# A change to a kernel

A Trainium2 kernel in raw Bass. Each change is traced through the code before it is run; then its result is given, and at the end why.

## The inputs

From the reference program:

~~~python
kernel_name = 'mk_xattn_seq_d4_seqx_r8_3c2079'
~~~

The reference program's inputs, by name, type and shape:

~~~text
x: float32 [8, 128, 256]
ctx_2048: float32 [8, 128, 256]
mask_Bx1xSxS2_ff0: float32 [8, 1, 128, 128]
mask_1x1xSxS2_fc1: float32 [1, 1, 128, 128]
mask_Bx1xSxS2_ff1: float32 [8, 1, 128, 128]
L0_xattn_Wqkv0: float32 [3072, 128]
L0_xattn_Wqkv1: float32 [3072, 128]
L0_xattn_Winj0: float32 [3072, 128]
L0_xattn_Winj1: float32 [3072, 128]
L0_xattn_Wo: float32 [128, 1024]
L0_xattn_bo: float32 [128]
L0_xattn_r_w_bias: float32 [16, 64]
L1_xattn_Wq: float32 [256, 256]
L1_xattn_bq: float32 [256]
L1_xattn_Wk: float32 [256, 64]
L1_xattn_bk: float32 [64]
L1_xattn_Wv: float32 [256, 64]
L1_xattn_bv: float32 [64]
L1_xattn_Wo: float32 [256, 256]
L1_xattn_bo: float32 [256]
L1_xattn_gamma: float32 [256]
L1_xattn_beta: float32 [256]
L2_xattn_ln1_scale: float32 [256]
L2_xattn_ln1_offset: float32 [256]
L2_xattn_wq1: float32 [256, 2048]
L2_xattn_bq1: float32 [2048]
L2_xattn_wk1: float32 [256, 2048]
L2_xattn_bk1: float32 [2048]
L2_xattn_wv1: float32 [256, 2048]
L2_xattn_bv1: float32 [2048]
L2_xattn_wo1: float32 [2048, 256]
L2_xattn_bo1: float32 [256]
L2_xattn_bias_k1: float32 [1, 1, 16, 128]
L2_xattn_bias_v1: float32 [1, 1, 16, 128]
L2_xattn_ln2_scale: float32 [256]
L2_xattn_ln2_offset: float32 [256]
L2_xattn_wq2: float32 [256, 2048]
L2_xattn_bq2: float32 [2048]
L2_xattn_wk2: float32 [256, 2048]
L2_xattn_bk2: float32 [2048]
L2_xattn_wv2: float32 [256, 2048]
L2_xattn_bv2: float32 [2048]
L2_xattn_wo2: float32 [2048, 256]
L2_xattn_bo2: float32 [256]
L2_xattn_bias_k2: float32 [1, 1, 16, 128]
L2_xattn_bias_v2: float32 [1, 1, 16, 128]
L2_xattn_ln_mlp_scale: float32 [256]
L2_xattn_ln_mlp_offset: float32 [256]
L2_xattn_w_fc1: float32 [256, 1024]
L2_xattn_b_fc1: float32 [1024]
L2_xattn_w_fc2: float32 [1024, 256]
L2_xattn_b_fc2: float32 [256]
L3_xattn_ln1_s: float32 [256]
L3_xattn_ln1_b: float32 [256]
L3_xattn_w_qkv: float32 [256, 768]
L3_xattn_b_qkv: float32 [768]
L3_xattn_w_ao: float32 [256, 256]
L3_xattn_b_ao: float32 [256]
L3_xattn_ln2_s: float32 [256]
L3_xattn_ln2_b: float32 [256]
L3_xattn_w_q: float32 [256, 256]
L3_xattn_b_q: float32 [256]
L3_xattn_w_kv: float32 [256, 512]
L3_xattn_b_kv: float32 [512]
L3_xattn_w_co: float32 [256, 256]
L3_xattn_b_co: float32 [256]
L3_xattn_ln3_s: float32 [256]
L3_xattn_ln3_b: float32 [256]
L3_xattn_w1: float32 [256, 1024]
L3_xattn_b1: float32 [1024]
L3_xattn_w2: float32 [1024, 256]
L3_xattn_b2: float32 [256]
~~~

## The kernel

This version passes the check below. Parts that the changes do not touch are left out, as marked.

~~~python
from contextlib import ExitStack
import numpy as np
import concourse.bass as bass
from concourse import mybir
F32 = mybir.dt.float32
F32R = mybir.dt.float32r
ALU = mybir.AluOpType
ACT = mybir.ActivationFunctionType
AX = mybir.AxisListType
P = 128
B = 8
D = 256
KC = D // P
T = B * P
NPAIR = 8
HALF = T // 2
# ... lines 17 to 27 left out
    NCOLS += _n
class Shared:
    def __init__(self, nc, ctx, ins):
        self.nc, self.ctx, self.ins = nc, ctx, ins
# ... lines 32 to 48 stand in the diff
        self.cx = sb("ctx_small", [P, 2, D])
        self.hn = sb("normalised", [P, 4, D])
# ... lines 51 to 60 stand in the diff
        self.cols = sb("bias_cols", [P, NCOLS])
        self.eps = sb("eps", [P, 2])
        self.consts = sb("consts", [P, 128 + 128 + 16 + 8])
        self.ident = self.consts[:, 0:128]
# ... lines 65 to 67 left out
        self.acc = [ctx.enter_context(nc.psum_tensor(f"acc{i}", [P, 512], F32)) for i in range(4)]
        self.pS = [ctx.enter_context(nc.psum_tensor(f"pS{i}", [P, 512], F32)) for i in range(2)]
        self.pT = ctx.enter_context(nc.psum_tensor("pT", [P, 512], F32))
        self.pC = ctx.enter_context(nc.psum_tensor("pC", [P, 512], F32))
    def row(self, name):
        return self.rows[:, ROWS.index(name), :]
    def col(self, name):
        at, n = COLS[name]
        return self.cols[:, at:at + n]
    def counts(self, kind, **totals):
        out = []
        for name, total in totals.items():
# ... lines 80 to 82 left out
            out.append(Count(*entry))
            entry[1] += total
        return out
    def sem(self, name):
        return self.ctx.enter_context(self.nc.semaphore(name))
# ... lines 88 to 90 left out
def wait(e, count, value):
    if isinstance(count, Count):
        e.wait_ge(count.sem, count.base + value)
    else:
        e.wait_ge(count, value)
class Ring:
    def __init__(self, kinds, depth):
        self.kinds, self.depth = kinds, depth
    def before(self, n, i):
        m = n - self.depth
        if m < 0:
            if isinstance(i, int) and i == 0:
                return None
# ... lines 104 to 111 stand in the diff
        s = g.sem
        self.loaded = s("l0_inputs_loaded")
        self.consts_loaded = s("l0_consts_loaded")
        self.rest_loaded = s("l0_biases_and_context_loaded")
        self.w_loaded = s("l0_pair_weights_loaded")
# ... lines 117 to 123 stand in the diff
        self.pt0 = s("l0_probsT_half0_ready")
        self.pt1 = s("l0_probsT_half1_ready")
        self.c_full = s("l0_c_bank_full")
        self.ctx = s("l0_ctx_ready")
# ... lines 128 to 133 left out
        self.f_x = s("l0_sum_ready")
        self.f_mean = s("l0_mean_ready")
        self.f_xc = s("l0_centered_ready")
        self.f_sq = s("l0_square_ready")
        self.f_var = s("l0_var_ready")
# ... lines 139 to 150 stand in the diff
        self.PT = g.PT[:, :, :].rearrange("p n (j h l) -> p n j h l", j=2, h=2)
        self.st = g.st[:, 0:64].rearrange("p (k n i h) -> p k n i h", k=4, n=4, i=2)
        self.bo = g.col("l0_bo")
        self.eps = g.eps[:, 0:1]
    def load_inputs(self, e):
        g, ins = self.g, self.g.ins
        e.dma_start(g.wA[:, 0:self.PACK], ins["l0_w"][0]).then_inc(self.w_loaded, 16)
        e.dma_start(self.z, ins["x_dbl"].rearrange("p (b l) -> p b l", b=B)).then_inc(self.loaded, 16)
        e.dma_start(self.u, ins["ctx_dbl"].rearrange("p (b l) -> p b l", b=B)).then_inc(self.loaded, 16)
# ... lines 160 to 162 left out
        e.dma_start(g.cT[:, :, :], ins["ctxT"]).then_inc(self.rest_loaded, 16)
        e.dma_start(g.rows[:, :, :].rearrange("p r n -> p (r n)"),
                    ins["rows"].broadcast_to([P, len(ROWS) * D])).then_inc(self.rest_loaded, 16)
    def sp(self, e):
# ... lines 167 to 173 stand in the diff
        with e.Fori(1, NPAIR) as p:
            pair(p)
    @staticmethod
    def at(array, p):
# ... lines 178 to 202 stand in the diff
            elif not (isinstance(p, int) and p == 0):
                e.wait_ge((self.pt1, self.ctx)[b], 8 * p)
            for j in range(2):
                for m, src in enumerate((self.z, self.u)):
                    mm = e.matmul((g.pT, g.pC)[b % 2][:, j * P:j * P + P], src[:, b, j * P:j * P + P],
                                  self.w[:, 2, 2 * j + m, :], start=m == 0, stop=m == 1)
            mm.then_inc(self.v_full, 1)
# ... lines 210 to 218 stand in the diff
                e.wait_ge(self.norm1, 8 * p + u + 1)
                if u == 0:
                    e.wait_ge(self.v_ready, 8 * p + 7)
                if not (isinstance(p, int) and p == 0 and u == 0):
# ... lines 223 to 225 left out
            for h in range(2):
                for it in range(2):
                    mm = e.transpose(g.pT[:, (2 * h + it) * P:(2 * h + it + 1) * P],
                                     self.E[:, u % 4, it, h, jt * P:jt * P + P], g.ident)
            mm.then_inc(self.t_full, 1)
        def context(u, h, p):
            if h == 0:
# ... lines 233 to 236 left out
                if not (isinstance(p, int) and p == 0 and u == 0):
                    e.wait_ge(self.ctx, 8 * p + u)
            for j in range(2):
                mm = e.matmul(g.pC[64 * h:64 * h + 64, 0:D], self.v[:, u, j, 64 * h:64 * h + 64],
                              self.PT[:, u % 2, j, h, :], start=j == 0, stop=j == 1)
            if h == 1:
                mm.then_inc(self.c_full, 1)
# ... lines 244 to 250 left out
        def steps(slots, p, first):
            for s in slots:
                for it in range(2):
                    if s < B:
                        scores(s, it, p)
                    if s < 2:
                        project_v(4 + 2 * s + it, p)
                    if 0 <= s - 2 < B:
                        transposes(s - 2, it, p)
                    if 0 <= s - 3 < B:
# ... lines 261 to 272 stand in the diff
            project_qk(p)
            steps(range(B + 1, B + 4), p - 1, first)
            for b in range(4):
                project_v(b, p)
            steps(range(B), p, False)
        e.wait_ge(self.rest_loaded, 48)
        pair(1, True)
        with e.Fori(2, NPAIR) as p:
            pair(p, False)
        steps(range(B, B + 4), NPAIR - 1, False)
        for c in range(4):
            e.wait_ge(self.f_x, c + 1)
            if c >= 2:
                e.wait_ge(self.f_xc, c - 1)
            e.matmul(g.pS[c % 2][:, :], g.mean_mat, self.xs(c), start=True, stop=True)\
# ... lines 288 to 291 left out
    def pe_var(self, e, c):
# ... lines 293 to 296 left out
        e.matmul((g.pT, g.pC)[c % 2][:, :], g.mean_mat, g.sm[:, c % 2, :], start=True, stop=True)\
            .then_inc(self.f_var, 1)
    def xs(self, c):
        return self.g.x[:, 2 * c:2 * c + 2, :].rearrange("p b l -> p (b l)")
# ... lines 301 to 323 stand in the diff
            if not isinstance(p, int) or p > 0 or u >= 4:
                e.wait_ge(self.t_full, 16 * p + 2 * (u - 4) + 2)
                e.wait_ge((self.norm0, self.norm1)[it], 8 * p + u - 3)
            for h in range(2):
                i = e.activation(self.E[:, u % 4, it, h, :], bank[it][:, h * D:h * D + D], ACT.Exp,
                                 bias=self.st[:, 1, u % 4, it, h:h + 1],
                                 accum_out=self.st[:, 2, u % 4, it, h:h + 1])
            i.then_inc(self.s_free, 1)
        def evacuate_t(u, p):
# ... lines 333 to 339 stand in the diff
                if 0 <= s - 2 < B:
# ... lines 341 to 356 stand in the diff
                e.wait_ge(self.f_var, c - 1)
            e.activation(g.sm[:, c % 2, :], self.xs(c), ACT.Square).then_inc(self.f_sq, 1)
        for c in range(4):
            e.wait_ge(self.f_var, c + 1)
            e.activation(g.E[:, c, 0:512], (g.pT, g.pC)[c % 2][:, :], ACT.Sqrt, bias=self.eps)\
                .then_inc(self.f_sd, 1)
    def dve(self, e):
        g = self.g
        bank = g.pS
        def maxes(u, it, p):
            e.wait_ge(self.s_full, 24 * p + 8 + 2 * u + it + 1)
            e.tensor_reduce(self.st[:, 1, u % 4, it, :],
# ... lines 369 to 375 stand in the diff
            e.wait_ge(self.rec, 16 * p + 2 * u + 2)
            for h in range(2):
                i = e.tensor_scalar(self.E[:, u % 4, 1, h, :], self.E[:, u % 4, 1, h, :],
                                    self.st[:, 3, u % 4, 1, h:h + 1], None, ALU.mult)
# ... lines 380 to 384 left out
        def evacuate_c(u, p):
            e.wait_ge(self.c_full, 8 * p + u + 1)
            if not (isinstance(p, int) and p == 0 and u < 2):
# ... lines 388 to 392 left out
        def steps(slots, p):
            for s in slots:
                if s < B:
                    maxes(s, 0, p)
                if 0 <= s - 2 < B:
                    evacuate_t(s - 2, p)
                if 0 <= s - 1 < B:
                    reciprocals(s - 1, 1, p)
                    normalise(s - 1, p)
                if s < 2:
                    evacuate_v(4 + 2 * s, p)
                if s < B:
                    reciprocals(s, 0, p)
                    maxes(s, 1, p)
                if s < 2:
# ... lines 408 to 427 stand in the diff
                .then_inc(self.f_xc, 1)
        for c in range(4):
            e.wait_ge(self.f_sd, c + 1)
# ... lines 431 to 433 left out
            e.tensor_tensor(self.xs(c), self.xs(c), g.PT[:, c % 2, 0:512], ALU.mult)\
                .then_inc(self.x_done, 2)
            if c >= 1:
# ... lines 437 to 458 stand in the diff
        wait(e, s.x_ready[0], s.x_ready[1](b))
        e.bn_stats(s.bn[:, b, :], s.g.x[:, b, :]).then_inc(s.stats.sem, 1)
    for b in (2 * k, 2 * k + 1):
        wait(e, s.stats, b + 1)
        e.bn_aggr(s.mv[:, b, :], s.bn[:, b, :]).then_inc(s.aggr.sem, 1)
def row_rstd(s, e, k):
    two = slice(2 * k, 2 * k + 2)
    wait(e, s.aggr, 2 * k + 2)
    e.tensor_scalar(s.ve[:, two], s.mv[:, two, 1], s.eps, None, ALU.add).then_inc(s.veps.sem, 1)
    wait(e, s.veps, k + 1)
    e.tensor_tensor(s.rs[:, two], s.ve[:, two], s.g.eps[:, 1:2].broadcast_to([P, 2]), ALU.pow)\
        .then_inc(s.rstd.sem, 1)
class NormT:
    def __init__(self, g, name, dst, x_ready, prev, norm=None, split=False):
        self.g, self.dst, self.x_ready, self.prev, self.norm = g, dst, x_ready, prev, norm
        self.split = split
        if split:
# ... lines 476 to 483 left out
        self.eps = 1e-5
# ... lines 485 to 517 left out
    def pe(self, e):
        g = self.g
        for sem, value in self.prev:
            wait(e, sem, value)
        for b in range(B):
# ... lines 523 to 528 left out
            for c in range(KC):
                src = g.hn[:, b % 4, c * P:c * P + P] if self.norm else g.x[:, b, c * P:c * P + P]
                mm = e.transpose(self.banks[b % 2][:, c * P:c * P + P], src, g.ident)
            mm.then_inc(self.t_full.sem, 1)
    def act(self, e):
        g = self.g
        for b in range(B):
            wait(e, self.t_full, b + 1)
            bank = self.banks[b % 2]
            if self.norm:
                scale, offset = self.norm
# ... lines 540 to 550 left out
    def high(self, e, b):
        wait(e, self.done, b + 1)
        ts = slice(b * P, b * P + P)
        e.activation(self.g.split[:, 1, 0, :, ts], self.dst[:, :, ts], ACT.Copy).then_inc(self.hi.sem, 1)
# ... lines 555 to 558 left out
class SplitContext:
# ... lines 560 to 565 left out
    def act(self, e):
        g = self.g
        for sem, value in self.free:
            wait(e, sem, value)
        for c in range(KC):
            for half in range(2):
                ts = slice(half * HALF, half * HALF + HALF)
                e.activation(g.split[:, 0, 0, c, ts], g.cT[:, c, ts], ACT.Copy).then_inc(self.hi, 1)
    def dve(self, e):
        g = self.g
        for c in range(KC):
            for half in range(2):
                ts = slice(half * HALF, half * HALF + HALF)
                e.wait_ge(self.hi, 2 * c + half + 1)
                e.tensor_tensor(g.split[:, 0, 1, c, ts], g.cT[:, c, ts],
                                g.split[:, 0, 0, c, ts].bitcast(F32), ALU.subtract).then_inc(self.lo, 1)
    def drained(self):
        return [(self.lo, 4)]
class Project:
    def __init__(self, g, name, prev, w_loaded, q_src, kv_src, wq, wk, wv, bq, bk, bv, groups,
                 keys_ahead=False):
        self.g, self.prev, self.w_loaded, self.keys_ahead = g, prev, w_loaded, keys_ahead
        self.srcs, self.ws, self.bs = (kv_src, q_src), (wk, wq), (bk, bq)
        self.kv_src, self.wv, self.bv, self.groups = kv_src, wv, bv, groups
        (self.full, self.qk, self.vs, self.ones) = g.counts(
            "project", projection_in_bank=16, q_k_ready=8, v_ready=B, v_ones_set=2)
        self.qT = g.qT[:, :].rearrange("p (m t) -> p m t", m=2)
        self.kT = g.kT[:, 0:2 * T].rearrange("p (m t) -> p m t", m=2)
# ... lines 594 to 597 left out
    def project(self, e, which):
        n = 4 * which
        for m in range(2):
            for half in range(2):
                if n >= 4:
                    wait(e, self.qk, n - 3)
                for c in range(KC):
                    mm = e.matmul(self.banks[n % 4][:, :], self.ws[which][:, c, m * P:m * P + P],
                                  self.srcs[which][:, c, half * HALF:half * HALF + HALF],
                                  start=c == 0, stop=c == KC - 1)
                mm.then_inc(self.full.sem, 1)
                n += 1
    def pe(self, e):
        for sem, value in self.prev + self.w_loaded:
            wait(e, sem, value)
# ... lines 613 to 616 left out
        for b in range(B):
# ... lines 618 to 621 left out
            for c in range(KC):
                mm = e.matmul(self.banks[b % 4][:, 0:width], self.kv_src[:, c, b * P:b * P + P],
                              self.wv[:, c, :], start=c == 0, stop=c == KC - 1)
            mm.then_inc(self.full.sem, 1)
    def evacuate(self, e, which):
        n, dst = 4 * which, (self.kT, self.qT)[which]
        for m in range(2):
            for half in range(2):
                wait(e, self.full, n + 1)
                e.activation(dst[:, m, half * HALF:half * HALF + HALF], self.banks[n % 4][:, :],
                             ACT.Identity, bias=self.bs[which][:, m:m + 1]).then_inc(self.qk.sem, 1)
# ... lines 633 to 637 left out
    def dve(self, e):
        n = 64 * self.groups
        wait(e, self.ones, 2)
        for b in range(B):
            wait(e, self.full, 8 + b + 1)
            e.tensor_tensor(self.vx[:, b, 0:self.groups, 0:64],
                            self.banks[b % 4][:, 0:n].rearrange("p (g n) -> p g n", g=self.groups),
                            self.bv[:, 0:n].rearrange("p (g n) -> p g n", g=self.groups),
                            ALU.add).then_inc(self.vs.sem, 1)
    def pool(self, e):
        for sem, value in self.prev:
            wait(e, sem, value)
# ... lines 650 to 654 left out
class SmallHeads:
    def __init__(self, g, name, prev, hd, scale, multiply, masks_ready):
        self.g, self.prev, self.hd, self.scale, self.multiply = g, prev, hd, scale, multiply
# ... lines 658 to 671 left out
        self.qT = g.qT[:, :].rearrange("p (m t) -> p m t", m=2)
        self.kT = g.kT[:, 0:2 * T].rearrange("p (m t) -> p m t", m=2)
        self.vx = g.big[:, 4096:8192].rearrange("p (b g n) -> p b g n", b=B, g=4)
        self.km = g.km[:, :, :].rearrange("p n (j t) -> p n j t", j=4)
        self.sm = g.sm[:, :, :].rearrange("p n (j t) -> p n j t", j=4)
# ... lines 677 to 689 left out
        for sem, value in self.prev + self.masks_ready:
# ... lines 691 to 712 left out
    def pe(self, e):
        g = self.g
        for sem, value in self.prev:
            wait(e, sem, value)
        for s in range(self.N + 4):
# ... lines 718 to 726 left out
            if 0 <= n < self.N:
# ... lines 728 to 730 left out
                for j in range(4):
                    mm = e.transpose(self.bT[n % 2][:, j * P:j * P + P], self.E[:, n % 4, j, :],
# ... lines 733 to 735 left out
            if 0 <= n < self.N:
# ... lines 737 to 740 left out
                for j in range(4):
                    mm = e.matmul(self.bC[n % 2][:, j * P:j * P + P], self.PT[:, n % 2, j, :],
                                  self.vx[:, b, 0 if self.hd == 8 else gr, :], start=True, stop=True)
                mm.then_inc(self.c_full.sem, 1)
    def act(self, e):
        for s in range(self.N + 2):
# ... lines 747 to 752 left out
            if n < self.N:
# ... lines 754 to 756 left out
                for j in range(4):
                    i = e.activation(self.E[:, n % 4, j, :], self.sm[:, n % 4, j, :], ACT.Exp,
                                     bias=self.mn[:, n % 4, j:j + 1], scale=-1.0)
                i.then_inc(self.exp.sem, 1)
    def dve(self, e):
        g, hd = self.g, self.hd
        for sem, value in self.masks_ready:
            wait(e, sem, value)
        for s in range(self.N + 5):
            n = s
            if n < self.N:
                b = self.unit(n)[0]
                wait(e, self.s_full, n + 1)
# ... lines 770 to 782 left out
            if n >= 0:
                b, gr, _, _ = self.unit(n)
                bank = self.bC[n % 2]
# ... lines 786 to 791 left out
                src = bass.AP(tensor=bank, offset=first, ap=[[512, P], [step, 4], [1, hd]])
                e.tensor_tensor(g.v[:, b, 4 * hd * gr:4 * hd * (gr + 1)]
                                .rearrange("p (j d) -> p j d", j=4), src,
                                self.rc[:, n % 4, :].unsqueeze(2).broadcast_to([P, 4, hd]),
                                ALU.mult).then_inc(self.done.sem, 1)
    def drained(self):
        return [(self.done, self.N), (self.pt, self.N)]
class OutProject:
    def __init__(self, g, name, prev, heads, wo, bo, x_read, w_loaded):
        self.g, self.prev, self.heads, self.wo, self.bo = g, prev, heads, wo, bo
        self.x_read, self.w_loaded = x_read, w_loaded
# ... lines 803 to 816 left out
    def pe(self, e):
        g = self.g
        for sem, value in self.prev + self.w_loaded:
            wait(e, sem, value)
        for s in range(B + 1):
            if s < B:
# ... lines 823 to 825 left out
                for c in range(KC):
                    mm = e.transpose(self.bT[b % 2][:, c * P:c * P + P], g.v[:, b, c * P:c * P + P],
                                     g.ident)
                mm.then_inc(self.t_full.sem, 1)
            b = s - 1
            if b >= 0:
# ... lines 832 to 834 left out
                for c in range(KC):
                    mm = e.matmul(self.bO[b % 2][:, 0:D], g.cx[:, b % 2, c * P:c * P + P],
                                  self.wo[:, c, :], start=c == 0, stop=c == KC - 1)
                mm.then_inc(self.o_full.sem, 1)
    def act(self, e):
        g = self.g
        for b in range(B):
# ... lines 842 to 844 left out
            e.activation(g.cx[:, b % 2, :], self.bT[b % 2][:, 0:D], ACT.Copy).then_inc(self.cx.sem, 1)
# ... lines 846 to 854 left out
class NormRows:
    def __init__(self, g, name, x_ready, eps, gamma, beta):
        self.g, self.x_ready, self.eps, self.gamma, self.beta = g, x_ready, eps, gamma, beta
# ... lines 858 to 867 left out
    def dve(self, e):
        g = self.g
        for k in range(GROUPS + 1):
            if k < GROUPS:
                row_stats(self, e, k)
                for b in (2 * k, 2 * k + 1):
                    wait(e, self.aggr, b + 1)
                    e.scalar_tensor_tensor(out=g.x[:, b, :], in0=g.x[:, b, :],
                                           scalar=self.mv[:, b, 0:1], in1=self.gamma,
                                           op0=ALU.subtract, op1=ALU.mult).then_inc(self.scaled.sem, 1)
            if k >= 1:
                wait(e, self.rstd, k)
                for b in (2 * k - 2, 2 * k - 1):
                    wait(e, self.scaled, b + 1)
                    e.scalar_tensor_tensor(out=g.x[:, b, :], in0=g.x[:, b, :],
                                           scalar=self.rs[:, b:b + 1], in1=self.beta,
                                           op0=ALU.mult, op1=ALU.add).then_inc(self.x.sem, 1)
# ... lines 885 to 887 left out
class Mlp:
# ... lines 889 to 891 left out
        (self.w_loaded, self.xb, self.f_full, self.gelu, self.o_full, self.x) = g.counts(
            "mlp", weights_loaded=32, x_plus_bias_ready=B, hidden_in_bank=16,
            gelu_ready=16, output_in_bank=B, x_ready=B)
# ... lines 895 to 898 left out
    def load(self, e):
        g = self.g
        for sem, value in self.w_free:
            wait(e, sem, value)
        e.dma_start(g.w1[:, :, :], g.ins[self.ins_names[0]]).then_inc(self.w_loaded.sem, 16)
        e.dma_start(g.w2[:, :, :], g.ins[self.ins_names[1]]).then_inc(self.w_loaded.sem, 16)
# ... lines 905 to 909 left out
    def pe(self, e):
        g = self.g
        for sem, value in self.prev:
            wait(e, sem, value)
        wait(e, self.w_loaded, 32)
        n = 0
        for half in range(2):
            for f in range(8):
                if n >= 4:
                    wait(e, self.gelu, n - 3)
                for c in range(KC):
                    mm = e.matmul(g.acc[n % 4][:, :], g.w1[:, c, f * P:f * P + P],
                                  g.hT[:, c, half * HALF:half * HALF + HALF],
                                  start=c == 0, stop=c == KC - 1)
                mm.then_inc(self.f_full.sem, 1)
                n += 1
        for b in range(B):
# ... lines 927 to 929 left out
            for f in range(8):
                mm = e.matmul(self.bO[b % 4][:, 0:D], self.gT[:, f, b * P:b * P + P], g.w2[:, f, :],
                              start=f == 0, stop=f == 7)
            mm.then_inc(self.o_full.sem, 1)
    def act(self, e):
        n = 0
        for half in range(2):
            for f in range(8):
                wait(e, self.f_full, n + 1)
                e.activation(self.gT[:, f, half * HALF:half * HALF + HALF], self.g.acc[n % 4][:, :],
                             self.func, bias=self.b1[:, f:f + 1]).then_inc(self.gelu.sem, 1)
                n += 1
    def dve(self, e):
        g = self.g
        for b in range(B):
            wait(e, self.xb, b + 1)
            wait(e, self.o_full, b + 1)
            e.tensor_tensor(g.x[:, b, :], self.bO[b % 4][:, 0:D], g.x[:, b, :], ALU.add)\
# ... lines 948 to 954 stand in the diff
    def __init__(self, g, name, layer, prev, x_read, bo, w_free, wo_free):
        self.g, self.layer, self.prev, self.x_read, self.bo = g, layer, prev, x_read, bo
        self.w_free, self.wo_free = w_free, wo_free
        (self.w_loaded, self.bv_loaded, self.wo_loaded, self.bvx, self.bk, self.xb,
         self.s_full, self.s_free, self.v_full, self.v_ready, self.t_full, self.pt, self.c_full,
         self.ctx, self.acc_done, self.q_bias, self.nmax, self.rec, self.norm, self.x,
         self.w_hi, self.w_lo) = g.counts(
# ... lines 962 to 969 left out
        self.w = g.wS[:, :, :].rearrange("p k (q c n) -> p k q c n", q=3, c=KC)
        self.bias = g.wA[:, 3 * KC * D:self.PACK]
        self.wo = g.wB[:, 0:2 * D].rearrange("p (h n) -> p h n", h=2)
        self.bias_v = g.wB[:, 2 * D:2 * D + 2]
        self.qT = g.qT[:, :].rearrange("p (h t) -> p h t", h=2)
        self.kT = g.kT[:, :].rearrange("p (h b t) -> p h b t", h=2, b=B)
# ... lines 976 to 979 left out
        self.ring = Ring(["act"] * 16, 2)
    def sp(self, e):
        at = Layer0.at
        w, rows, wo = self.sources()
# ... lines 984 to 990 left out
    def load_first(self, e):
        w, rows, wo = self.sources()
        for sem, value in self.w_free:
            wait(e, sem, value)
        self.load_w(e, w[0:1].rearrange("a p n -> (a p) n"), rows[0:1])
        for sem, value in self.wo_free:
            wait(e, sem, value)
        self.load_wo(e, wo[0:1].rearrange("a p n -> (a p) n"))
    def load_w(self, e, w, rows):
        g = self.g
        e.dma_start(g.wA[:, 0:self.PACK], w).then_inc(self.w_loaded.sem, 16)
        e.dma_start(g.bv[:, :, :].rearrange("p k n -> p (k n)"), rows.broadcast_to([P, 2 * D]))\
            .then_inc(self.bv_loaded.sem, 16)
    def project(self, e, which, p=0):
        g = self.g
        if which == 0:
            wait(e, self.w_lo, 2 * p + 1)
        n = 4 * which
        for h in range(2):
            for half in range(2):
                self.claim(e, n, p)
                for i, (c, kw, ks) in enumerate(PARTS):
                    mm = e.matmul(g.pS[n % 2][:, :], self.w[:, kw, 1 - which, c, h * P:h * P + P],
                                  g.split[:, which, ks, c, half * HALF:half * HALF + HALF],
                                  start=i == 0, stop=i == len(PARTS) - 1)
                mm.then_inc(self.s_full.sem, 1)
                n += 1
    def claim(self, e, n, p):
        need = self.ring.before(n, p)
        if need is not None:
            wait(e, self.s_free, need[1])
    def evacuate(self, e, which, p=0):
        n = 4 * which
        for h in range(2):
            for half in range(2):
                wait(e, self.s_full, 16 * p + n + 1)
                bank = self.g.pS[n % 2]
# ... lines 1028 to 1036 left out
                i.then_inc(self.s_free.sem, 1)
# ... lines 1038 to 1040 left out
    def pe(self, e):
        g = self.g
        bank = g.pS
        def project_v(b, p):
# ... lines 1045 to 1048 left out
            if b == 0:
                wait(e, self.w_lo, 2 * p + 2)
            for i, (c, kw, ks) in enumerate(PARTS):
                mm = e.matmul((g.pT, g.pC)[b % 2][:, 0:D], g.split[:, 0, ks, c, b * P:b * P + P],
                              self.w[:, kw, 2, c, :], start=i == 0, stop=i == len(PARTS) - 1)
            mm.then_inc(self.v_full.sem, 1)
        def scores(u, p):
            self.claim(e, 8 + u, p)
            if u == 0:
                wait(e, self.s_free, 16 * p + 8)
                wait(e, self.bk, 2 * p + 2)
            for h in range(2):
                mm = e.matmul(bank[u % 2][:, h * (P + 1):(h + 1) * (P + 1)],
                              self.qT[:, h, u * P:u * P + P], self.kT[:, h, u, :],
                              start=True, stop=True)
            mm.then_inc(self.s_full.sem, 1)
        def transposes(u, p):
# ... lines 1066 to 1070 left out
            for h in range(2):
                mm = e.transpose(g.pT[:, h * P:h * P + P], self.E[:, u % 4, h, 0:P], g.ident)
            mm.then_inc(self.t_full.sem, 1)
        def context(u, p):
# ... lines 1075 to 1079 left out
            for h in range(2):
                mm = e.matmul(g.pC[:, h * P:h * P + P], g.v[:, u, h * P:h * P + P],
                              self.PT[:, u % 2, h, :], start=True, stop=True)
            mm.then_inc(self.c_full.sem, 1)
        def output(u, p, first):
# ... lines 1085 to 1087 left out
            for h in range(2):
                mm = e.matmul(g.acc[u // 2][:, (u % 2) * D:(u % 2) * D + D],
# ... lines 1090 to 1092 left out
            mm.then_inc(self.acc_done.sem, 1)
        def steps(slots, p, first):
            for s in slots:
                if s < B:
                    scores(s, p)
                if s < 3:
                    project_v(2 + 2 * s, p)
                    project_v(3 + 2 * s, p)
                if 0 <= s - 2 < B:
                    transposes(s - 2, p)
                if 0 <= s - 3 < B:
                    context(s - 3, p)
                if 0 <= s - 4 < B:
                    output(s - 4, p, first)
        for sem, value in self.prev:
            wait(e, sem, value)
# ... lines 1109 to 1112 left out
        def pair(p, first):
            steps(range(B, B + 1), p - 1, first)
            self.project(e, 0, p)
            self.project(e, 1, p)
            steps(range(B + 1, B + 4), p - 1, first)
            for b in range(2):
                project_v(b, p)
            steps(range(B), p, False)
# ... lines 1121 to 1124 left out
    def act(self, e):
        g = self.g
        bank = g.pS
        def exps(u, p):
# ... lines 1129 to 1136 left out
            i.then_inc(self.s_free.sem, 1)
        def evacuate_t(u, p):
            wait(e, self.t_full, 8 * p + u + 1)
            e.activation(self.PT[:, u % 2], g.pT[:, 0:D].rearrange("p (h t) -> p h t", h=2),
                         ACT.Copy).then_inc(self.pt.sem, 1)
        def steps(slots, p):
            for s in slots:
                if s < B:
                    exps(s, p)
                if 0 <= s - 2 < B:
                    evacuate_t(s - 2, p)
# ... lines 1148 to 1156 left out
    def dve(self, e):
        g = self.g
        bank = g.pS
# ... lines 1160 to 1188 left out
        def steps(slots, p, more):
            for s in slots:
                if s < B:
                    maxes(s, p)
                if s < 3:
                    evacuate_v(2 + 2 * s, p)
                if 0 <= s - 1 < B:
                    normalise(s - 1, p)
                if s < 3:
                    evacuate_v(3 + 2 * s, p)
                if 0 <= s - 3 < B:
                    evacuate_c(s - 3, p)
                if more and s == 5:
                    wait(e, self.w_loaded, 16 * (p + 2))
                    self.high(e, 0, 2 * KC * D)
                if more and s == 6:
                    self.high(e, 2 * KC * D, 3 * KC * D)
        def pair(p, more):
            for b in range(2):
                evacuate_v(b, p)
            steps(range(B), p, more)
# ... lines 1210 to 1223 left out
        for sem, value in self.prev:
# ... lines 1225 to 1298 left out
        for sem, value in self.free:
            wait(e, sem, value)
        for dst, src in self.loads:
# ... lines 1302 to 1309 left out
        self.g, self.loaded, self.free = g, loaded, free
        self.sem = g.sem(f"{name}_amask_ready")
    def pool(self, e):
        for sem, value in self.loaded + self.free:
# ... lines 1314 to 1321 left out
def plan(g, stop):
# ... lines 1323 to 1341 left out
    split = SplitContext(g, [(l0.acc_done, 64), (l0.f_x, 4)])
# ... lines 1343 to 1407 left out
        for sem, value in self.prev:
# ... lines 1409 to 1441 left out
def layout(a):
# ... lines 1443 to 1450 left out
    rwb = f["L0_xattn_r_w_bias"].reshape(NPAIR, P, 1)
# ... lines 1452 to 1454 left out
    flat = lambda w: w.reshape(P, -1)
# ... lines 1456 to 1460 left out
    w, wo, rows = [], [], []
    for i in "12":
# ... lines 1463 to 1465 left out
        bias = np.stack([n(k).reshape(NPAIR, 2, P) for k in ("bq", "bk", "bias_k")])
        w.append(np.concatenate([m, bias.transpose(1, 3, 0, 2).reshape(NPAIR, P, 6)], axis=2))
# ... lines 1468 to 1483 left out
    rows = {"l1_bv": np.concatenate([f["L1_xattn_bv"], np.zeros(D - 64, np.float32)]),
# ... lines 1485 to 1493 left out
        np.eye(P, dtype=np.float32), np.full((P, P), 1.0 / P, np.float32),
# ... lines 1495 to 1507 left out
~~~

## The check

Each version is built for the chip and then run in the instruction-level simulator with its race detector on. The run must end, and the outputs must be finite and agree with the reference within bounds. A version can fail by a data race, a semaphore race, a deadlock, NaN or inf, wrong values, a read of memory that it has not written, or a refusal by the build. The simulator fills memory that was never written with NaN and refuses most reads of bytes that still belong to an earlier tile.

## Change 1, to the kernel above

~~~diff
--- before.py
+++ after.py
@@ -32,17 +32,26 @@
         self.shared = {}
         def sb(name, shape, dtype=F32):
             return ctx.enter_context(nc.sbuf_tensor(name, shape, dtype))
-        with nc.sbuf_tensor("big", [P, 8192], F32) as big:
-            self.big = big
-        self.split = sb("split_sources", [P, 2, 2, KC, T], F32R)
+        def alias(parts, size, name, shape):
+            with ExitStack() as inner:
+                out = [inner.enter_context(nc.sbuf_tensor(n, dims, F32)) for n, dims in parts]
+            out.append(sb(name, shape, F32R))
+            if size > int(np.prod(shape[1:])):
+                sb(name + "_rest", [P, size - int(np.prod(shape[1:]))])
+            return out
+        self.big, self.split = alias([("big", [P, 8192])], 8192, "split_sources", [P, 2, 2, KC, T])
+        self.w2, self.wC, self.kz_hi = alias([("w_fc2", [P, 8, D]), ("weights_c", [P, 2048])], 4096,
+                                             "l0_keys_high", [P, 4096])
+        self.sm, self.km, self.bv, self.kz_lo = alias(
+            [("masked_scores", [P, 4, 512]), ("masked_keys", [P, 3, 512]),
+             ("value_bias_rows", [P, 2, D])], 4096, "l0_keys_low", [P, 4096])
+        self.qT, self.kT, self.q_parts = alias(
+            [("qT", [P, 2 * T]), ("kT", [P, 2 * B * (P + 1)])], 2 * T + 2 * B * (P + 1),
+            "l0_queries_parts", [P, 2, 2 * T])
         self.wS = sb("split_pair_weights", [P, 2, 3 * KC * D], F32R)
-        self.sm = sb("masked_scores", [P, 4, 512])
-        self.km = sb("masked_keys", [P, 3, 512])
         self.x = sb("x_residual", [P, B, D])
         self.hT = sb("hT", [P, KC, T])
         self.cT = sb("ctxT", [P, KC, T])
-        self.qT = sb("qT", [P, 2 * T])
-        self.kT = sb("kT", [P, 2 * B * (P + 1)])
         self.v = sb("v", [P, B, D])
         self.E = sb("probs", [P, 4, 1024])
         self.PT = sb("probsT", [P, 2, 1024])
@@ -51,10 +60,7 @@
         self.wA = sb("weights_a", [P, 2048])
         self.wB = sb("weights_b", [P, 2 * D + 2])
         self.w1 = sb("w_fc1", [P, KC, 1024])
-        self.w2 = sb("w_fc2", [P, 8, D])
-        self.wC = sb("weights_c", [P, 2048])
         self.rows = sb("bias_rows", [P, len(ROWS), D])
-        self.bv = sb("value_bias_rows", [P, 2, D])
         self.mask = sb("mask", [P, B, P])
         self.amask = sb("additive_mask", [P, B, P])
         self.st = sb("stats", [P, 256])
@@ -104,8 +110,11 @@
             m, i = m + len(self.kinds), i - 1
         kind = self.kinds[m]
         return kind, i * self.kinds.count(kind) + self.kinds[:m + 1].count(kind)
+PAIRS = [(0, 0), (0, 1), (1, 0)]
+PARTS = [(c, *pair) for c in range(KC) for pair in PAIRS]
 class Layer0:
     SCALE = 64 ** -0.5
+    QK = [(q, half, chunk) for q in range(2) for half in range(2) for chunk in range(2)]
     PACK = 12 * P + 1
     def __init__(self, g):
         self.g = g
@@ -117,7 +126,13 @@
         self.wo_loaded = s("l0_wo_loaded")
         self.consts_set = s("l0_key_zeros_set")
         self.s_full = s("l0_s_bank_full")
-        self.s_free = s("l0_s_bank_free")
+        self.s_free = s("l0_s_bank_free_by_act")
+        self.src_hi = s("l0_inputs_high_ready")
+        self.src_lo = s("l0_inputs_low_ready")
+        self.w_hi = s("l0_weights_high_ready")
+        self.w_lo = s("l0_weights_low_ready")
+        self.qk_hi = s("l0_q_k_high_ready")
+        self.qk_lo = s("l0_q_k_low_ready")
         self.v_full = s("l0_values_in_bank")
         self.v_ready = s("l0_values_ready")
         self.t_full = s("l0_t_bank_full")
@@ -139,12 +154,15 @@
         self.f_sd = s("l0_std_ready")
         self.f_rs = s("l0_rstd_ready")
         self.x_done = s("l0_output_ready")
-        self.z = g.big[:, 0:2048].rearrange("p (b l) -> p b l", b=B)
-        self.u = g.big[:, 2048:4096].rearrange("p (b l) -> p b l", b=B)
-        self.kz = g.big[:, 4096:8192].rearrange("p (b h l) -> p b h l", b=B, h=2)
-        self.qT = g.qT[:, :].rearrange("p (b l) -> p b l", b=B)
+        self.z = g.x[:, :, :]
+        self.u = g.hT[:, :, :].rearrange("p c t -> p (c t)").rearrange("p (b l) -> p b l", b=B)
+        flat = [[g.split[:, m, k, :, :].rearrange("p c t -> p (c t)") for k in range(2)] for m in range(2)]
+        self.zu = [[a.rearrange("p (b l) -> p b l", b=B) for a in parts] for parts in flat]
+        self.kz = [a[:, :].rearrange("p (b h l) -> p b h l", b=B, h=2) for a in (g.kz_hi, g.kz_lo)]
+        self.q = [g.q_parts[:, k, :].rearrange("p (b l) -> p b l", b=B) for k in range(2)]
         self.v = g.v[:, :, :].rearrange("p b (j n) -> p b j n", j=2)
         self.w = g.wA[:, 0:12 * P].rearrange("p (q m o) -> p q m o", q=3, m=4)
+        self.ws = [g.wS[:, k, 0:8 * P].rearrange("p (q m o) -> p q m o", q=2, m=4) for k in range(2)]
         self.rwb = g.wA[:, 12 * P:12 * P + 1]
         self.wo = g.wB[:, 0:P]
         self.E = g.E[:, :, :].rearrange("p n (i h l) -> p n i h l", i=2, h=2)
@@ -167,7 +185,7 @@
         g, ins = self.g, self.g.ins
         def pair(p):
             e.wait_ge(self.v_ready, 8 * p)
-            e.wait_ge(self.s_free, 24 * p - 16)
+            e.wait_ge(self.qk_lo, 8 * p)
             e.dma_start(g.wA[:, 0:self.PACK], self.at(ins["l0_w"], p)).then_inc(self.w_loaded, 16)
             e.wait_ge(self.acc_done, 8 * p)
             e.dma_start(self.wo, self.at(ins["l0_wo"], p)).then_inc(self.wo_loaded, 16)
@@ -178,25 +196,23 @@
         return array[bass.ds(p, 1)].rearrange("a p n -> (a p) n")
     def pe(self, e):
         g = self.g
-        ring = Ring(["act"] * 24, 2)
+        ring = Ring(["dve"] * 8 + ["act"] * 16, 2)
         bank = g.pS
         def claim(n, p):
             need = ring.before(n, p)
             if need is not None:
-                e.wait_ge(self.s_free, need[1])
+                e.wait_ge({"dve": self.qk_lo, "act": self.s_free}[need[0]], need[1])
         def project_qk(p):
-            e.wait_ge(self.w_loaded, 16 * (p + 1))
-            n = 0
-            for q in range(2):
-                for chunk in range(2):
-                    for half in range(2):
-                        claim(n, p)
-                        for m, src in enumerate((self.z, self.u)):
-                            mm = e.matmul(bank[n % 2][:, :], self.w[:, q, 2 * chunk + m, :],
-                                          src[:, 4 * half:4 * half + 4, chunk * P:chunk * P + P],
-                                          start=m == 0, stop=m == 1)
-                        mm.then_inc(self.s_full, 1)
-                        n += 1
+            e.wait_ge(self.w_lo, 4 * (p + 1))
+            for n, (q, half, chunk) in enumerate(self.QK):
+                claim(n, p)
+                if isinstance(p, int) and p == 0 and n < 3:
+                    e.wait_ge(self.src_lo, 4 if n < 2 else 8)
+                bs, ls = slice(4 * half, 4 * half + 4), slice(chunk * P, chunk * P + P)
+                for i, (m, kw, ks) in enumerate(PARTS):
+                    mm = e.matmul(bank[n % 2][:, :], self.ws[kw][:, q, 2 * chunk + m, :],
+                                  self.zu[m][ks][:, bs, ls], start=i == 0, stop=i == len(PARTS) - 1)
+                mm.then_inc(self.s_full, 1)
         def project_v(b, p):
             if b >= 2:
                 e.wait_ge(self.v_ready, 8 * p + b - 1)
@@ -210,9 +226,11 @@
         def scores(u, it, p):
             claim(8 + 2 * u + it, p)
             if (u, it) == (0, 0):
-                e.wait_ge(self.s_free, 24 * p + 8)
-            e.matmul(bank[it][:, :], self.qT[:, u, it * P:it * P + P],
-                     self.kz[:, u, :, :], start=True, stop=True).then_inc(self.s_full, 1)
+                e.wait_ge(self.qk_lo, 8 * p + 8)
+            for i, (kq, kk) in enumerate(PAIRS):
+                mm = e.matmul(bank[it][:, :], self.q[kq][:, u, it * P:it * P + P],
+                              self.kz[kk][:, u, :, :], start=i == 0, stop=i == len(PAIRS) - 1)
+            mm.then_inc(self.s_full, 1)
         def transposes(u, jt, p):
             if jt == 0:
                 e.wait_ge(self.norm0, 8 * p + u + 1)
@@ -261,12 +279,11 @@
                         context(s - 3, it, p)
                 if 0 <= s - 4 < B:
                     output(s - 4, p, first)
-        e.wait_ge(self.loaded, 32)
         project_qk(0)
         for b in range(4):
             project_v(b, 0)
         e.wait_ge(self.consts_loaded, 16)
-        e.wait_ge(self.consts_set, 4)
+        e.wait_ge(self.consts_set, 6)
         steps(range(B), 0, True)
         def pair(p, first):
             steps(range(B, B + 1), p - 1, first)
@@ -301,23 +318,29 @@
     def act(self, e):
         g = self.g
         bank = g.pS
-        def evacuate_qk(p):
-            n = 0
-            for q in range(2):
-                for chunk in range(2):
-                    for half in range(2):
-                        e.wait_ge(self.s_full, 24 * p + n + 1)
-                        src = bank[n % 2][:, :].rearrange("p (b l) -> p b l", b=4)
-                        bs, ls = slice(4 * half, 4 * half + 4), slice(chunk * P, chunk * P + P)
-                        if q == 0:
-                            i = e.activation(self.qT[:, bs, ls], src, ACT.Identity, bias=self.rwb)
-                        else:
-                            e.activation(self.kz[0:64, bs, 0, ls], src[0:64], ACT.Copy,
+        def high_sources():
+            e.wait_ge(self.loaded, 32)
+            for half in range(2):
+                for m, src in enumerate((self.z, self.u)):
+                    for b in (4 * half, 4 * half + 2):
+                        e.activation(self.zu[m][0][:, b:b + 2, :], src[:, b:b + 2, :], ACT.Copy)\
+                            .then_inc(self.src_hi, 1)
+        def high_weights(k):
+            ws = slice(4 * P * k, 4 * P * (k + 1))
+            e.activation(g.wS[:, 0, ws], g.wA[:, ws], ACT.Copy).then_inc(self.w_hi, 1)
+        def high_qk(p):
+            for n, (q, half, chunk) in enumerate(self.QK):
+                e.wait_ge(self.s_full, 24 * p + n + 1)
+                src = bank[n % 2][:, :].rearrange("p (b l) -> p b l", b=4)
+                bs, ls = slice(4 * half, 4 * half + 4), slice(chunk * P, chunk * P + P)
+                if q == 0:
+                    i = e.activation(self.q[0][:, bs, ls], src, ACT.Identity, bias=self.rwb)
+                else:
+                    for h in range(2):
+                        rows = slice(64 * h, 64 * h + 64)
+                        i = e.activation(self.kz[0][rows, bs, h, ls], src[rows], ACT.Copy,
                                          scale=self.SCALE)
-                            i = e.activation(self.kz[64:128, bs, 1, ls], src[64:128], ACT.Copy,
-                                             scale=self.SCALE)
-                        i.then_inc(self.s_free, 1)
-                        n += 1
+                i.then_inc(self.qk_hi, 1)
         def exps(u, it, p):
             e.wait_ge(self.nmax, 16 * p + 2 * u + it + 1)
             e.wait_ge(self.s_full, 24 * p + 8 + 2 * u + it + 1)
@@ -333,7 +356,7 @@
             e.wait_ge(self.t_full, 16 * p + 2 * u + 2)
             e.activation(self.PT[:, u % 2, 1, :, :], g.pT[:, :].rearrange("p (h l) -> p h l", h=2),
                          ACT.Copy).then_inc(self.pt1, 1)
-        def steps(slots, p):
+        def steps(slots, p, more):
             for s in slots:
                 if s < B:
                     exps(s, 0, p)
@@ -341,16 +364,25 @@
                     evacuate_t(s - 2, p)
                 if s < B:
                     exps(s, 1, p)
-        evacuate_qk(0)
-        steps(range(B), 0)
-        def pair(p):
-            steps(range(B, B + 1), p - 1)
-            evacuate_qk(p)
-            steps(range(B + 1, B + 4), p - 1)
-            steps(range(B), p)
-        with e.Fori(1, NPAIR) as p:
-            pair(p)
-        steps(range(B, B + 4), NPAIR - 1)
+                if more and s in (4, 5):
+                    if s == 4:
+                        e.wait_ge(self.w_loaded, 16 * (p + 2))
+                    high_weights(s - 4)
+        def pair(p, more):
+            steps(range(B, B + 1), p - 1, True)
+            high_qk(p)
+            steps(range(B + 1, B + 4), p - 1, True)
+            steps(range(B), p, more)
+        e.wait_ge(self.w_loaded, 16)
+        for k in range(2):
+            high_weights(k)
+        high_sources()
+        high_qk(0)
+        steps(range(B), 0, True)
+        with e.Fori(1, NPAIR - 1) as p:
+            pair(p, True)
+        pair(NPAIR - 1, False)
+        steps(range(B, B + 4), NPAIR - 1, False)
         for c in range(4):
             e.wait_ge(self.f_xc, c + 1)
             if c >= 2:
@@ -369,7 +401,7 @@
                             bank[it][:, :].rearrange("p (h l) -> p h l", h=2), AX.X, ALU.max,
                             negate=True).then_inc(self.nmax, 1)
         def reciprocals(u, it, p):
-            e.wait_ge(self.s_free, 24 * p + 8 + 2 * u + it + 1)
+            e.wait_ge(self.s_free, 16 * p + 2 * u + it + 1)
             e.reciprocal(self.st[:, 3, u % 4, it, :], self.st[:, 2, u % 4, it, :])\
                 .then_inc(self.rec, 1)
         def normalise(u, p):
@@ -408,20 +440,48 @@
                     evacuate_v(5 + 2 * s, p)
                 if 0 <= s - 3 < B:
                     evacuate_c(s - 3, p)
+        def low_qk(p):
+            for n, (q, half, chunk) in enumerate(self.QK):
+                e.wait_ge(self.qk_hi, 8 * p + n + 1)
+                src = bank[n % 2][:, :].rearrange("p (b l) -> p b l", b=4)
+                bs, ls = slice(4 * half, 4 * half + 4), slice(chunk * P, chunk * P + P)
+                if q == 0:
+                    i = e.scalar_tensor_tensor(out=self.q[1][:, bs, ls], in0=src, scalar=self.rwb,
+                                               in1=self.q[0][:, bs, ls].bitcast(F32),
+                                               op0=ALU.add, op1=ALU.subtract)
+                else:
+                    for h in range(2):
+                        rows = slice(64 * h, 64 * h + 64)
+                        i = e.scalar_tensor_tensor(out=self.kz[1][rows, bs, h, ls], in0=src[rows],
+                                                   scalar=self.SCALE,
+                                                   in1=self.kz[0][rows, bs, h, ls].bitcast(F32),
+                                                   op0=ALU.mult, op1=ALU.subtract)
+                i.then_inc(self.qk_lo, 1)
         def pair(p):
             for b in range(4):
                 evacuate_v(b, p)
             steps(range(B), p)
+        n = 0
+        for half in range(2):
+            for m, src in enumerate((self.z, self.u)):
+                for b in (4 * half, 4 * half + 2):
+                    e.wait_ge(self.src_hi, n + 1)
+                    e.tensor_tensor(self.zu[m][1][:, b:b + 2, :], src[:, b:b + 2, :],
+                                    self.zu[m][0][:, b:b + 2, :].bitcast(F32), ALU.subtract)\
+                        .then_inc(self.src_lo, 1)
+                    n += 1
+        low_qk(0)
         pair(0)
         with e.Fori(1, NPAIR) as p:
-            steps(range(B, B + 4), p - 1)
+            steps(range(B, B + 1), p - 1)
+            low_qk(p)
+            steps(range(B + 1, B + 4), p - 1)
             pair(p)
         steps(range(B, B + 4), NPAIR - 1)
         for c in range(4):
             e.wait_ge(self.acc_done, 8 * (NPAIR - 1) + 2 * c + 2)
             e.scalar_tensor_tensor(out=self.xs(c), in0=g.acc[c][:, :], scalar=self.bo,
-                                   in1=self.z[:, 2 * c:2 * c + 2, :].rearrange("p b l -> p (b l)"),
-                                   op0=ALU.add, op1=ALU.add).then_inc(self.f_x, 1)
+                                   in1=self.xs(c), op0=ALU.add, op1=ALU.add).then_inc(self.f_x, 1)
         for c in range(4):
             e.wait_ge(self.f_mean, c + 1)
             e.tensor_tensor(self.xs(c), self.xs(c), g.pS[c % 2][:, :], ALU.subtract)\
@@ -437,22 +497,38 @@
                 e.wait_ge(self.x_done, 2 * c)
     def pool(self, e):
         g = self.g
-        e.memset(self.kz[64:128, :, 0, :], 0.0).then_inc(self.consts_set, 1)
-        e.wait_ge(self.consts_set, 1)
-        e.memset(self.kz[0:64, :, 1, :], 0.0).then_inc(self.consts_set, 1)
-        e.wait_ge(self.consts_set, 2)
-        e.memset(self.eps, 1e-5).then_inc(self.consts_set, 1)
-        e.wait_ge(self.consts_set, 3)
-        e.memset(g.eps[:, 1:2], -0.5).then_inc(self.consts_set, 1)
-        def pair(p):
+        def low_weights(k):
+            ws = slice(2 * P * k, 2 * P * (k + 1))
+            e.tensor_tensor(g.wS[:, 1, ws], g.wA[:, ws], g.wS[:, 0, ws].bitcast(F32), ALU.subtract)\
+                .then_inc(self.w_lo, 1)
+        n = 0
+        for a in self.kz:
+            for h in range(2):
+                rows = slice(64 - 64 * h, 128 - 64 * h)
+                if n:
+                    e.wait_ge(self.consts_set, n)
+                e.memset(a[rows, :, h, :].bitcast(F32), 0.0).then_inc(self.consts_set, 1)
+                n += 1
+        for k, value in enumerate((1e-5, -0.5)):
+            e.wait_ge(self.consts_set, n)
+            e.memset(g.eps[:, k:k + 1], value).then_inc(self.consts_set, 1)
+            n += 1
+        for k in range(4):
+            e.wait_ge(self.w_hi, k // 2 + 1)
+            low_weights(k)
+        def pair(p, more):
             for u in range(B):
                 e.wait_ge(self.rec, 16 * p + 2 * u + 1)
                 e.tensor_tensor(self.E[:, u % 4, 0, :, :], self.E[:, u % 4, 0, :, :],
                                 self.st[:, 3, u % 4, 0, :].unsqueeze(2).broadcast_to([P, 2, D]),
                                 ALU.mult).then_inc(self.norm0, 1)
-        pair(0)
-        with e.Fori(1, NPAIR) as p:
-            pair(p)
+                if more and u >= 4:
+                    e.wait_ge(self.w_hi, 2 * p + 3 + (u - 4) // 2)
+                    low_weights(u - 4)
+        pair(0, True)
+        with e.Fori(1, NPAIR - 1) as p:
+            pair(p, True)
+        pair(NPAIR - 1, False)
 GROUPS = B // 2
 def row_stats(s, e, k):
     for b in (2 * k, 2 * k + 1):
@@ -948,7 +1024,6 @@
                 .then_inc(self.x.sem, 1)
     def drained(self):
         return [(self.x, B), (self.gelu, 16)]
-PARTS = [(c, left, right) for c in range(KC) for left, right in ((0, 0), (0, 1), (1, 0))]
 class CrossAttention:
     SCALE = 128 ** -0.5
     PACK = 3 * KC * D + 6
~~~

### Trace

**Step 1. Hunks in order.**
- `Shared`: `alias` gives five F32R tensors the bytes of older ones: split over `big`; `kz_hi` over `w2`+`wC`; `kz_lo` over `sm`+`km`+`bv`; `q_parts` over `qT`+`kT`.
- `PARTS` moves up, now built from a new `PAIRS`; `QK` lists eight (q, half, chunk) triples.
- `Layer0.__init__`: semaphores `src_hi/lo`, `w_hi/lo`, `qk_hi/lo`; z becomes `g.x`, u becomes `g.hT`; views `zu`, `kz`, `q`, `ws`.
- `sp`: the `wA` reload waits `qk_lo`.
- `pe`: the ring becomes 8 dve + 16 act; `project_qk` and `scores` run three split products; `consts_set` 6.
- `act`: `high_sources`, `high_weights`, `high_qk`; the loop runs 1..6 and pair 7 is peeled.
- `dve`: `low_qk`, a source-low prologue, the `s_free` count in `reciprocals`, `f_x` in place.
- `pool`: four key memsets, two eps memsets, `low_weights`.

**Step 2. Do the aliases fit?**
`w2` 2048 + `wC` 2048 = 4096 floats. `sm` 2048 + `km` 1536 + `bv` 512 = 4096. `qT` 2048 + `kT` 2064 = 4112 against 4096, so `_rest` takes 16. `big` 8192 equals 2·2·2·1024. No net growth, hence no space refusal.

**Step 3. Is the weight split ordered?**
ACT waits `w_loaded` 16, then two copies of 512 columns raise `w_hi` to 2. Pool's k=0..3 wait 1,1,2,2 and write 256 columns each, 1024 = 8P, with `w_lo` 4. PE waits `4 * (p + 1)`.

In pair p, ACT at s=4 waits `16 * (p + 2)` and raises `w_hi` to 2p+3, at s=5 to 2p+4. Pool at u=4..7 waits `2 * p + 3 + (u - 4) // 2`, that is 2p+3, 2p+3, 2p+4, 2p+4. For p=0: 3,3,4,4. For p=6 the last is 16, and ACT has made 2+7·2=16. Pair 7 passes False on both engines. Counts agree.

Overwriting `wS` at s=4 follows `exps(4, ...)`, whose `s_full` wait lies behind `project_qk(p)` on PE; Pool's earlier read of the high part lies behind `w_lo`, which PE waited on. Pool's write of the low part follows `rec`, also behind those scores.

**Step 4. Can the new waits deadlock?**
ACT at s=4 of pair p needs the load of p+1. SP needs `v_ready` 8(p+1) and `qk_lo` 8(p+1), and before that `acc_done` 8p. PE finishes the outputs of p-1 before `project_v(0, p)`, and `project_v` ends at slot 1. All precede slot 4, so the load can issue.

Pool at u=4 increments `norm0` before waiting on `w_hi`; ACT up to that copy needs `exps(4)` (norms of u=0) and `evacuate_t(2)` (norm0 of u=2). The `norm0` counts come from earlier Pool work, `norm1` of u=0 from DVE's `normalise`. At s=5, `evacuate_t(3)` needs u=3 only. No cycle.

At a pair boundary, DVE's s=8 does `evacuate_t(6)`, `normalise(7)` and `evacuate_c(5)` before `low_qk(p)`. PE's s=8 gives transposes of 6 and context 5 before `project_qk(p)`; ACT runs its s=8 before `high_qk(p)`. All three engines share the order, and PE's s=9 transposes of 7 find their norms already made.

**Step 5. Ring counts and banks.**
For n=8, 9, m=6, 7: kind dve, values 8p+7, 8p+8 on `qk_lo`. For n=10, m=8: act, 16p+1 on `s_free`. For n=0, 1 with p≥1, m=22, 23: 16(p-1)+15 and +16. For p=0 the result is None.

Does ACT meet DVE in a bank? DVE reads bank n%2 after `qk_hi` n+1, while ACT moves to the other bank. ACT returns to n+2 only after `s_full`, which PE raises after `qk_lo` n+1. The PSUM page of the Trainium skill says two engines on one bank and quadrant collide, reads included; these waits keep them apart.

`reciprocals` waits `16 * p + 2 * u + it + 1`, matching 16 `exps` increments per pair.

**Step 6. First trip of the sources.**
`src_hi` order: half 0 gives z b=0, z b=2, u b=0, u b=2; then half 1. DVE follows with n+1. PE waits 4 for n=0, 1 (half 0) and 8 for n=2 (half 1). ACT waited `loaded` 32, so PE's fp32 `project_v` reads of z and u are covered through `src_lo`.

**Step 7. Low parts and operand legality.**
`(src + rwb) - q[0]` has one PSUM input and two SBUF ones, the scalar a `[P, 1]`. The Vector engine may take one PSUM tensor, so it is legal. The key form uses rows 0..63 or 64..127 alike for output and both inputs. ACT's single increment after the h=1 write also covers h=0, ACT being a strict FIFO queue whose writes go to separate halves.

`rwb` sits in `wA`, and SP reloads after `qk_lo` 8p, which covers the ACT and DVE reads. Pool's reads of `wA` precede `w_lo`, hence PE and `qk_lo`.

**Step 8. Key zeros.**
Rows 64..127 for h=0 and 0..63 for h=1, in both key tensors: four memsets, plus eps two, total 6, and PE waits 6. They go through `bitcast(F32)` into F32R storage. Whether the builder objects to an unrounded producer is not stated by the Trainium skill; zero is exact either way.

**Step 9. Arithmetic.**
`PARTS` yields, per m, hi·hi, hi·lo, lo·hi with weight `2 * chunk + m`, start on the first of six and stop on the last. `scores` uses `PAIRS` alike. Dropping lo·lo costs little, as the existing `CrossAttention` does with the same `PARTS`.

**Step 10. z in `g.x`, u in `g.hT`.**
`f_x` c=0 waits `acc_done` 58; all of pair 7's `project_v` precedes those outputs on PE, so overwriting x is safe. `g.sm`, now under `kz_lo`, is first written by Square after `f_xc`, behind `f_x` and so after c=0's `acc_done` 58. Do scores for u=2..7 still read `kz_lo` then? `f_xc` needs PE's mean matmul, which PE issues after every slot. Closed. `SplitContext` waits `acc_done` 64 before writing split.

**Step 11. Later writers of the aliased bytes.**
`Mlp.load` writes `w2` after `w_free`; `load_first` writes `bv` after its `w_free`; loads into `wC` wait `free`, if they are given one. Pair 7's scores read these bytes until its last slots, so a list that is met before those scores are done would race. The lists stand in `plan`, left out and unchanged, as is any outside use of `l0.s_free`, which now ends at 128. The printed lines show no early writer.

**Step 12. Weighing.**
Counts, banks, first reads and loop ends all agree in the printed code. The riskiest new access is the reading of `kz_hi` and `kz_lo` over buffers that later layers load; within layer 0 it is closed by `e.wait_ge(self.qk_lo, 8 * p + 8)`, and for Square by the mean matmul's place on PE. A prefetch into `wC`, `w2` or `bv` during pair 7 would be a data race and is the main remaining doubt. The forecast is a pass.

Verdict before the run: it passes the check (chance of passing: 66 in 100).

### Result

The version passed the check.

## Why change 1 passed

A near version failed with a data race:

~~~text
RaceCondition: Serialization hazard (Pool instruction with Q7 core 4 writing SBUF partitions 64-79 then Pool instruction with Q7 core 0 writing SBUF partitions 64-79): the earlier instruction is Pool instruction #12 and engine Pool is only synchronized with Pool instructions through #6 when the current instruction issues; two Q7 cores both reading, or both writing, the same 16 SBUF partitions at the same time can corrupt data and hang the Pool engine (seen on trn2 hardware). Make the Pool engine wait for the earlier instruction's completion before it issues the current one.
Earlier instruction:
[cut]
~~~

From that version to this one:

~~~diff
--- before.py
+++ after.py
@@ -502,15 +502,19 @@
             e.tensor_tensor(g.wS[:, 1, ws], g.wA[:, ws], g.wS[:, 0, ws].bitcast(F32), ALU.subtract)\
                 .then_inc(self.w_lo, 1)
-        e.memset(self.kz[0][64:128, :, 0, :].bitcast(F32), 0.0).then_inc(self.consts_set, 1)
-        e.wait_ge(self.consts_set, 1)
-        e.memset(self.eps, 1e-5).then_inc(self.consts_set, 1)
-        e.wait_ge(self.consts_set, 2)
-        e.memset(g.eps[:, 1:2], -0.5).then_inc(self.consts_set, 1)
+        n = 0
+        for a in self.kz:
+            for h in range(2):
+                rows = slice(64 - 64 * h, 128 - 64 * h)
+                if n:
+                    e.wait_ge(self.consts_set, n)
+                e.memset(a[rows, :, h, :].bitcast(F32), 0.0).then_inc(self.consts_set, 1)
+                n += 1
+        for k, value in enumerate((1e-5, -0.5)):
+            e.wait_ge(self.consts_set, n)
+            e.memset(g.eps[:, k:k + 1], value).then_inc(self.consts_set, 1)
+            n += 1
         for k in range(4):
             e.wait_ge(self.w_hi, k // 2 + 1)
             low_weights(k)
-        e.memset(self.kz[0][0:64, :, 1, :].bitcast(F32), 0.0).then_inc(self.consts_set, 1)
-        e.memset(self.kz[1][64:128, :, 0, :].bitcast(F32), 0.0).then_inc(self.consts_set, 1)
-        e.memset(self.kz[1][0:64, :, 1, :].bitcast(F32), 0.0).then_inc(self.consts_set, 1)
         def pair(p, more):
             for u in range(B):
~~~

The fragile place is Pool's prologue. The four memsets of `self.kz` start at partition 64, 0, 64 and 0, while both eps memsets, `low_weights` and the `norm0` products start at 0 over all 128 partitions. Q7 cores are counted from the operand's start, so partitions 64-79 belong to core 0 when the start is 64 and to core 4 in a full-height instruction.

The rule comes from the message: two cores may not write the same 16 partitions at once, so Pool must wait for the earlier instruction. The Trainium skill's GPSIMD page adds that consecutive Pool instructions are no barrier between cores.

In this version `e.wait_ge(self.consts_set, n)` stands before every constant memset but the first, and the first eps memset waits for all four key memsets. From there every further instruction of this `pool` starts at 0, so each core keeps its partitions.

The near version put three key memsets after `low_weights(k)`, with no wait between. Its message has core 4 and then core 0 writing 64-79: likely a `low_weights` as #12, then `self.kz[1][64:128, :, 0, :]`. The printed part of the message names no lines. `consts_set` reaches 6 in both versions, so only order and waits differ.

On a chip. No chip run of this version is shown, and a pass in the simulator leaves that open.

The trace in hindsight. The forecast was right. Steps 3 to 5 carried it: weight counts, ring values and bank hand-over, recounted, hold. Step 8 came nearest to the fragile place, but it counted the four memsets and two eps memsets without testing the waits between them or the change of start partition.

Step 1 is false: "five F32R tensors". `alias` is called four times, giving `split`, `kz_hi`, `kz_lo` and `q_parts`; `wS` is not aliased. Step 11's "until its last slots" is loose: `scores` runs only where `s < B`, so pair 7 stops reading these bytes at slot 7, before its slots 8 to 11.

The pass settles for the build and the simulator the doubts on the `bitcast(F32)` memsets in step 8 and on early writers of the aliased bytes in step 11. Step 11 rested on `plan`, which is left out. The data race that step 12 feared was not reported for this version.

To carry over. Where a change adds or moves Pool instructions whose operands start at different partitions, work out which core reads and which core writes each 16 partitions, and check that Pool waits for the earlier instruction wherever the core changes between two reads or between two writes.
